# A change to a kernel

A Trainium2 kernel in Tile. Each change is traced through the code before it is run; then its result is given, and at the end why.

## The inputs

The reference program's inputs, by name, type and shape:

~~~text
x: float32 [2708, 512]
adj: int32 [2708, 2708]
L0_gnn_W_nb: float32 [512, 512]
L0_gnn_b_nb: float32 [512]
L0_gnn_W_line: float32 [512, 512]
L0_gnn_b_line: float32 [512]
L1_gnn_W_self: float32 [512, 512]
L1_gnn_b_self: float32 [512]
L1_gnn_W_nb: float32 [512, 512]
L1_gnn_b_nb: float32 [512]
L1_gnn_W_comb: float32 [1024, 512]
L1_gnn_b_comb: float32 [512]
L2_gnn_W: float32 [8, 512, 64]
L2_gnn_a: float32 [8, 128]
L3_gnn_W1: float32 [8, 512, 64]
L3_gnn_a1: float32 [8, 128]
L3_gnn_Wo: float32 [512, 512]
L3_gnn_ao: float32 [1024]
L3_gnn_lin1_w: float32 [512, 1024]
L3_gnn_lin1_b: float32 [1024]
L3_gnn_lin2_w: float32 [1024, 512]
L3_gnn_lin2_b: float32 [512]
~~~

## The kernel

This version passes the check below. Parts that the changes do not touch are left out, as marked.

~~~python
from contextlib import ExitStack, nullcontext
from itertools import chain
import concourse.bass as bass
import concourse.tile as tile
from concourse import mybir, bass_isa
from concourse.masks import make_identity
from concourse._compat import with_exitstack
F32 = mybir.dt.float32
F32R = mybir.dt.float32r
BF16 = mybir.dt.bfloat16
F8 = mybir.dt.float8e4
AF = mybir.ActivationFunctionType
OP = mybir.AluOpType
AX = mybir.AxisListType
PSUM = bass.MemoryType.PSUM
P = 128
D = 512
KD = D // P
EPS = 1e-5
ALPHA = 0.2
# ... lines 21 to 34 left out
):
    nc = tc.nc
    N = x.shape[0]
    NT = -(-N // P)
    FULL = N // P
    H, HO = l2_w.shape[0], l2_w.shape[2]
    HC = HO + 1
    FF = l3_lin1_w.shape[1]
    KF = FF // P
    def rows(t):
        return min(P, N - t * P)
    def bcast(vec, n):
        return bass.AP(tensor=vec.tensor, offset=vec.offset, ap=[[0, P], [1, n]])
    const = ctx.enter_context(tc.tile_pool(name="const", bufs=1))
    big = ctx.enter_context(tc.tile_pool(name="big", bufs=1))
    dram = ctx.enter_context(tc.tile_pool(name="dram", bufs=1, space=bass.MemoryType.DRAM))
    ident = const.tile([P, P], F32, name="ident")
    make_identity(nc, ident)
    identb = const.tile([P, P], BF16, name="identb")
    nc.vector.tensor_copy(identb, ident)
    G = 8
    ones = const.tile([P, P], F32, name="ones")
    nc.vector.memset(ones, 1.0)
    half = const.tile([P, 1], F32, name="half")
    nc.vector.memset(half, -0.5)
    iso = const.tile([P, NT], F32, name="iso")
    has = const.tile([P, NT], F32, name="has")
    rdeg = const.tile([P, NT], F32, name="rdeg")
    rkeep = const.tile([P, NT], F32, name="rkeep")
    dcol = const.tile([P, NT, H], F32, name="dcol")
    nc.vector.memset(dcol, 0.0)
    maskT = big.tile([P, NT, NT * P], F8, name="maskT")
    r0_dram = dram.tile([N, D], F32, name="r0_dram")
    x1_dram = dram.tile([N, D], F32, name="x1_dram")
    z1_dram = dram.tile([N, D], F32, name="z1_dram")
    x2_dram = dram.tile([N, D], F32, name="x2_dram")
# ... lines 71 to 76 stand in the diff
            if behind:
                tc.add_manual_dep(i, behind[0], mybir.DependencyInfo(
                    mybir.DependencyClass.NoSync, mybir.DependencyReason.DATA), reason="order")
            behind[:] = [i.name]
    def as_it_comes(ins):
        return ins
    def layer_norm(pool, y, n, dst, on_scalar=False):
        st = pool.tile([P, 6], F32, name="ln_st")
        nc.vector.bn_stats(st[:n], y)
        mv = pool.tile([P, 2], F32, name="ln_mv")
        nc.vector.bn_aggr(mv[:n], st[:n])
        rs = pool.tile([P, 1], F32, name="ln_rs")
        nc.vector.tensor_scalar(rs[:n], mv[:n, 1:2], EPS, None, op0=OP.add)
        nc.gpsimd.tensor_tensor(rs[:n], rs[:n], half[:n], OP.pow)
        if not on_scalar:
            nc.vector.tensor_scalar(dst, y, mv[:n, 0:1], rs[:n], op0=OP.subtract, op1=OP.mult)
            return
        nc.vector.scalar_tensor_tensor(mv[:n, 0:1], mv[:n, 0:1], -1.0, rs[:n], op0=OP.mult, op1=OP.mult)
        nc.scalar.activation(dst, y, AF.Identity, bias=mv[:n, 0:1], scale=rs[:n])
    def transposed(pool, psum, src, n, name, order=as_it_comes):
        ps = psum.tile([P, KD, P], F32, name="ps_tr")
        for k in range(KD):
            order(nc.tensor.transpose(ps[:, k, :n], src[:, k * P:(k + 1) * P], ident[:n, :n]))
        dst = pool.tile([P, KD, P], F32, name=name)
        nc.scalar.copy(dst[:, :, :n], ps[:, :, :n])
        return dst
    def transpose_weight(room, psum, dst, src):
        for ki in range(KD):
            wr = room[ki]
            nc.sync.dma_start(wr, src[ki * P:(ki + 1) * P, :])
            ps = psum.tile([P, KD, P], F32, name="ps_tr")
            for ko in range(KD):
                pe(nc.tensor.transpose(ps[:, ko, :], wr[:, ko * P:(ko + 1) * P], ident))
            nc.vector.tensor_copy(dst[:, :, ki * P:(ki + 1) * P], ps)
    fast = ctx.enter_context(ExitStack())
    ahead = fast.enter_context(tc.tile_pool(name="ahead", bufs=2))
    def weight_tile():
        return ahead.tile([P, KD, 2, D // 2 + H], F32, name="w", bufs=1)
# ... lines 115 to 125 left out
    def fetched(src, t, n, pool=ahead, name="rows", bufs=None):
        x_ = pool.tile([P, D], F32, name=name, bufs=bufs or (3 if pool is ahead else None))
        nc.sync.dma_start(x_[:n], src[t * P:t * P + n, :])
        return x_[:n]
# ... lines 130 to 139 left out
    wa = const.tile([P, 3, KD, 2, H], F32, name="wa")
    def leaky(dst, u):
        return nc.vector.scalar_tensor_tensor(dst, u, 0.01, u, op0=OP.mult, op1=OP.max)
    with ExitStack() as phase:
# ... lines 144 to 155 left out
        ps_tr = phase.enter_context(tc.tile_pool(name="ps_tr", bufs=2, space=PSUM))
        ps_mm = phase.enter_context(tc.tile_pool(name="ps_mm", bufs=1, space=PSUM))
        ps_a = phase.enter_context(tc.tile_pool(name="ps_a", bufs=4, space=PSUM))
        sums = lambda dtype=F32, shape=(P, D): ps_a.tile(list(shape), dtype, name="acc", tag="acc")
        sm = phase.enter_context(tc.tile_pool(name="l01", bufs=2))
        def bias(src):
            b = sm.tile([P, D], F32, name="bias", bufs=1)
            nc.scalar.dma_start(b, src)
            return b
        highs = {}
        def keep_y(t, n, pm):
            highs[t] = nc.scalar.copy(yH[:n, t, :], pm[:n])
# ... lines 168 to 173 stand in the diff
        HERE = NT - 8
        cuts = [(b, min(b + 4, NT)) for b in range(0, NT, 4)]
        cuts = cuts[-1:] + cuts[:-1]
        turns = [t for b in cuts for t in range(*b)]
        def load_mask(i, m):
            n = rows(turns[i])
            nc.gpsimd.dma_start(m[:n], adj[turns[i] * P:turns[i] * P + n, :], max_dma_last_dim=N * 2)
            return m
        def count(i, m):
            t, n = turns[i], rows(turns[i])
            nc.scalar.activation(m[:n], m[:n], AF.Sigmoid, bias=gate[:n], scale=STEP, accum_out=cnts[:n, t:t + 1])
        def place(i, m, places, part, of):
            n = rows(turns[i])
            c0, c1 = N * part // of, N * (part + 1) // of
            nc.vector.tensor_tensor_scan(places[:n, :c1 - c0], m[:n, c0:c1], over[:n].to_broadcast([n, c1 - c0]),
                                         places[:n, c0 - N * (part - 1) // of - 1:][:, :1] if part else -KEEP - 0.5,
                                         OP.add, OP.min)
            return nc.vector.tensor_mul(m[:n, c0:c1], m[:n, c0:c1], places[:n, :c1 - c0])
        def turn(i, m, psum, order=as_it_comes):
            t, n = turns[i], rows(turns[i])
            for g0 in range(0, NT, G):
                g1 = min(g0 + G, NT)
                ps = psum()
                for j in range(g0, g1):
                    w = rows(j)
                    order(nc.tensor.transpose(ps[:w, j - g0, :n], m[:n, j * P:j * P + w], identb[:n, :n]))
                parts = [(P, g0, min(g1, FULL))] + ([(rows(FULL), FULL, NT)] if g1 > FULL else [])
                for w, a, b in parts:
                    if a < b:
                        nc.scalar.activation(maskT[:w, a:b, t * P:t * P + n], ps[:w, a - g0:b - g0, :n], AF.Sign,
                                             saturate=False)
                yield
        def rows_of(src):
            return early(2, NT, lambda t: fetched(src, t, rows(t)))
        with ExitStack() as ph:
            st = ph.enter_context(tc.tile_pool(name="l0a", bufs=1))
            wnT, wlT = weight(), weight2
            room = [maskT[:, G + k, :4 * D].bitcast(F32) for k in range(2 * KD)]
            xs = rows_of(x)
            xTs = early(0, NT, lambda t, order=as_it_comes: transposed(ahead, ps_tr, xs(t), rows(t), "xT", order))
            transpose_weight(room[:KD], ps_tr, wnT, l0_w_nb)
            lows = {}
            for t in range(2):
                xT = xTs(t, order=pe)
                lows[t] = keep_y(t, P, product(xT, P, wnT, 0, pe))
            transpose_weight(room[KD:], ps_tr, wlT, l0_w_line)
            b_line = bias(bcast(l0_b_line, D))
            masks = early(1, HERE, lambda i: load_mask(i, st.tile([P, N], BF16, name="m", bufs=3)))
            masks(0)
            nc.gpsimd.memset(maskT[:, NT - 1, :], 0.0)
            nc.gpsimd.memset(maskT[:, :, N:], 0.0)
            counted = turned = 0
            for t in range(NT):
                n = rows(t)
                if t > 1:
                    lows[t] = keep_y(t, n, product(xTs(t, order=pe), n, wnT, 0, pe))
                xT = xTs(t)
                if t + 1 < NT:
                    xTs(t + 1, order=pe)
                while turned < counted - (t + 1 < NT):
                    for _ in turn(turned, masks(turned), lambda: sums(BF16, (P, G, P)), pe):
                        pass
                    turned += 1
                now = counted < min(HERE, -(-(t - 1) * HERE // (NT - 5)))
                if now:
                    m, places = masks(counted), st.tile([P, N // 2], BF16, name="places", bufs=1)
                    with tc.issue_after(highs[t].ins):
                        count(counted, m)
                    with tc.issue_after(lows[t].ins):
                        place(counted, m, places, 0, 2)
# ... lines 244 to 251 stand in the diff
                        place(counted, m, places, 1, 2)
                    counted += 1
        with ExitStack() as ph:
            st = ph.enter_context(tc.tile_pool(name="l0b", bufs=1))
            b_nb = bias(bcast(l0_b_nb, D))
            def kept(b, j):
                w = (b[1] - b[0]) * P
                kT = st.tile([P, 4 * P], F32R, name="kT", bufs=2)
                made = nc.scalar.activation(kT[:, :w], maskT[:, j, b[0] * P:b[0] * P + w], AF.Relu, scale=-1.0)
                return kT, made
            def other_masks():
                def room(i):
                    r = (ahead.tile([P, 2 * KD * (D + 2 * H)], BF16, name="w", tag="w", bufs=1) if i % 2 else
                         st.tile([P, 2 * KD * D], BF16, name="spare", tag="spare"))
                    m = r[:, :N]
                    load_mask(i, m)
                    return m, r[:, N:N + N // 4 + 1]
                got = {HERE: room(HERE)}
                for i in range(HERE, NT):
                    if i + 1 < NT:
                        got[i + 1] = room(i + 1)
                    m, places = got.pop(i)
# ... lines 274 to 284 left out
                    psum = (ps_mm.tile([P, G, P], BF16, name=f"pm{k % 2}") for k in range(3))
                    for _ in turn(i, m, lambda: next(psum)):
                        yield
                nc.vector.tensor_scalar(iso, cnts, 0.5, None, op0=OP.is_lt)
                nc.vector.tensor_scalar(rdeg, cnts, 1.0, None, op0=OP.max)
                nc.vector.reciprocal(rdeg, rdeg)
            def reciprocals(ts_):
                nc.vector.tensor_scalar(has[:, ts_], cnts[:, ts_], 0.5, None, op0=OP.is_gt)
                one = rkeep[:, ts_]
                nc.vector.tensor_scalar(one, cnts[:, ts_], KEEP, 1.0, op0=OP.min, op1=OP.max)
                nc.vector.reciprocal(one, one)
# ... lines 296 to 304 stand in the diff
                    nc.gpsimd.dma_start(x1_dram[t * P:t * P + n, :], u[:n])
                    yield
            wnb, wself = [], weight2
            acc = sm.tile([P, D], F32, name="u")
            bias1 = sm.tile([P, D], F32, name="bias1", bufs=1)
            def weights1():
                spare = st.tile([P, KD, D], F32, name="spare", tag="spare")
                first = weight()
                nc.sync.dma_start(bias1, bcast(l1_b_comb, D))
                for i, (w_in, b_in, wc, dst) in enumerate(((l1_w_self, l1_b_self, first, wself),
                                                           (l1_w_nb, l1_b_nb, spare, None))):
# ... lines 316 to 321 left out
                    if dst is None:
                        dst = weight()
                        wnb.append(dst)
                    for m in range(KD):
                        xT = transposed(ahead, ps_tr, fetched(w_in, m, P), P, "xT")
                        yield
                        nc.scalar.copy(dst[:, m, :], product(xT, P, wc, 1))
                        if i == 0 and m == 0:
                            nc.vector.tensor_scalar(acc, wc[:, 0, :], bc[:, 0:1], None, op0=OP.mult)
                        else:
                            nc.vector.scalar_tensor_tensor(acc, wc[:, m, :], bc[:, m:m + 1], acc,
                                                           op0=OP.mult, op1=OP.add)
                        yield
                pm = ps_mm.tile([P, D], F32, name="pm1")
                nc.tensor.matmul(pm, ones, acc, start=True, stop=True)
                nc.vector.tensor_add(bias1, pm, bias1)
                yield
            def vectors():
                spare = st.tile([P, KD, D], F32, name="spare", tag="spare")
                steps = [(layer, i, k) for layer in range(len(atts)) for i in range(2) for k in range(KD)]
                def load(s):
                    layer, i, k = steps[s]
                    w_src, w_view, a_srcs, heads = atts[layer]
                    ab, wr = spare[:, s // KD % 2, :], spare[:, 2 + s % 2, :]
# ... lines 346 to 351 left out
                for s, (layer, i, k) in enumerate(steps):
# ... lines 353 to 355 left out
                    nc.vector.tensor_reduce(wa[:, layer, k, i, :heads],
                                            wr.rearrange("p (h o) -> p h o", h=heads), AX.X, OP.add)
                    yield
            todo, both = iter(()), chain(other_masks(), weights1(), vectors())
            kT, nxt_made = kept(cuts[0], 0)
            for i, b in enumerate(cuts):
                ts_ = range(*b)
                pa = {t: sums() for t in ts_}
                for j in range(NT):
                    if j + 1 < NT:
                        nxt, nxt_made = kept(b, j + 1)
                    elif i + 1 < len(cuts):
                        nxt, nxt_made = kept(cuts[i + 1], 0)
                    for t in ts_:
                        for y in (yH, yL):
                            nc.tensor.matmul(pa[t], kT[:, (t - b[0]) * P:(t - b[0] + 1) * P], y[:, j, :],
                                             start=(j == 0 and y is yH), stop=(j == NT - 1 and y is yL))
                    kT = nxt
                    if j % 3:
                        next(todo, None)
                    with tc.issue_after(nxt_made.ins):
                        next(both, None)
                with tc.issue_after(nxt_made.ins):
                    reciprocals(slice(*b))
                us = {}
                for t in ts_:
                    n = rows(t)
                    us[t] = st.tile([P, D], F32, name=f"u{t - b[0]}")
                    nc.scalar.activation(us[t][:n], pa[t][:n], AF.Copy, scale=rkeep[:n, t:t + 1])
# ... lines 385 to 387 left out
            xs = rows_of(x1_dram)
            xTs = early(0, NT, lambda t: transposed(ahead, ps_tr, xs(t), rows(t), "xT"))
            for t in range(NT):
                n = rows(t)
                xT = xTs(t)
                keep_y(t, n, product(xT, n, wnb[0], 0))
# ... lines 394 to 396 left out
                pm = product(xT, n, wself, 1)
                u = sm.tile([P, D], F32, name="u")
                nc.vector.tensor_add(u[:n], pm[:n], bias1[:n])
                nc.gpsimd.dma_start(z1_dram[t * P:t * P + n, :], u[:n])
                next(todo, None)
        with ExitStack() as ph:
            st = ph.enter_context(tc.tile_pool(name="l1b", bufs=2))
            for t in range(NT):
                n = rows(t)
                x1 = fetched(x1_dram, t, n, st, "x1")
                z1 = fetched(z1_dram, t, n, st, "z1")
                pa = sums()
                for g0 in range(0, NT, G):
                    g1 = min(g0 + G, NT)
                    mf = st.tile([P, G, P], F32R, name="mf")
                    nc.scalar.copy(mf[:, :g1 - g0, :], maskT[:, g0:g1, t * P:(t + 1) * P])
                    for j in range(g0, g1):
                        for y in (yH, yL):
                            nc.tensor.matmul(pa, mf[:, j - g0, :], y[:, j, :],
                                             start=(j == 0 and y is yH), stop=(j == NT - 1 and y is yL))
                u = sm.tile([P, D], F32, name="u")
                nc.vector.scalar_tensor_tensor(u[:n], pa[:n], rdeg[:n, t:t + 1], z1, op0=OP.mult, op1=OP.add)
                nc.vector.scalar_tensor_tensor(u[:n], u[:n], 0.0, x1, op0=OP.max, op1=OP.add)
                layer_norm(sm, u[:n], n, u[:n])
                nc.gpsimd.dma_start(x2_dram[t * P:t * P + n, :], u[:n])
    late = fast.enter_context(tc.tile_pool(name="late", bufs=1))
    R2 = late.tile([P, NT, D], F32, name="R2")
    nc.gpsimd.memset(R2[:, NT - 1, :], 0.0)
    vcol = late.tile([P, NT + 2, H], F32, name="vcol")
    bcol = late.tile([P, NT, H], F32, name="bcol")
    parts_m = late.tile([P, NT, H, 3], BF16, name="parts_m")
    parts_c = late.tile([P, NT, H, 12], BF16, name="parts_c")
    for c in (parts_m, parts_c):
        nc.gpsimd.memset(c, 0.0)
    pairs_c = parts_c.rearrange("p t (q k) c -> p t q k c", k=2)
    pick_m = late.tile([P, 4, H], F32, name="pick_m")
    pick_c = late.tile([P, 4, 2, 2], F32, name="pick_c")
    for g in range(4):
        rows_m = ident[:, 32 * g:32 * g + 3 * H].rearrange("p (h i) -> p h i", i=3)
# ... lines 436 to 443 stand in the diff
    for c in (ucol, ecol, vcol, bcol):
        nc.gpsimd.memset(c, 0.0)
    rcs = late.tile([P, 2, H, 12], F32, name="rcs")
    okc = const.tile([P, 4], F32, name="okc")
    nc.vector.tensor_scalar(rdeg, iso, 0.0, None, op0=OP.is_equal, op1=OP.add, accum_out=okc[:, 3:4])
    expected = float(P * NT * (2 * H + 2))
    def split(pool, dst, src):
        rest = pool.tile([P, NT, H], F32, name="rest", bufs=1)[:, :src.shape[1], :src.shape[2]]
# ... lines 452 to 456 left out
    def project(name, source, layer, v_dram, cuts, turned=None, first=None):
        w_src, w_view, _, heads = atts[layer]
# ... lines 459 to 462 left out
                src = (w_src[4 * a:4 * a + 4, k * P:(k + 1) * P, :].rearrange("h p o -> p h o") if heads > 1 else
                       w_src[k * P:(k + 1) * P, a * D // 2:(a + 1) * D // 2].rearrange("p (h o) -> p h o", h=1))
                nc.scalar.dma_start(w[:, k, a, :D // 2].rearrange("p (h o) -> p h o", h=hh), src)
        nc.gpsimd.tensor_copy(w[:, :, :, D // 2:D // 2 + heads], wa[:, layer, :, :, :heads])
        with ExitStack() as ph:
            sm = ph.enter_context(tc.tile_pool(name=f"{name}_s", bufs=2))
            ps_tr = ph.enter_context(tc.tile_pool(name=f"{name}_ptr", bufs=2, space=PSUM))
            ps_v, ps_mm = (ph.enter_context(tc.tile_pool(name=f"{name}_{k}", bufs=2, space=PSUM))
# ... lines 471 to 496 stand in the diff
                if t + 1 < NT:
                    xTs(t + 1)
                pm = [ps_mm.tile([P, D // 2 + H], F32, name=f"pm{a}") for a in range(2)]
                twice = heads > 1 and t == LAST
                if twice:
                    nc.gpsimd.memset(xT[:, :, n:TWIN], 0.0)
                    nc.gpsimd.tensor_copy(xT[:, :, TWIN:TWIN + n], xT[:, :, :n])
                elif t == LAST:
                    nc.gpsimd.memset(R2[TWIN:2 * TWIN, LAST, :], 0.0)
                m = TWIN + n if twice else n
                for k in range(KD):
                    for a in range(2):
                        nc.tensor.matmul(pm[a][:m, :D // 2 + heads], xT[:, k, :m], w[:, k, a, :D // 2 + heads],
# ... lines 510 to 513 left out
                nc.vector.tensor_copy(d, pm[1][:n, D // 2:D // 2 + heads])
                b = bs[t] = sm.tile([P, H], F32, name="b")
                nc.vector.tensor_scalar(b[:n, :heads], pm[0][:n, D // 2:D // 2 + heads], -RANGE, RANGE,
                                        op0=OP.max, op1=OP.min)
                if twice:
                    for k in range(2):
                        at = slice(k * TWIN, k * TWIN + n)
                        d2 = pm[1][at, D // 2 + k:D // 2 + heads:2]
                        nc.scalar.activation(ecol[at, t, k::2], d2, AF.Exp, scale=ALPHA)
                        for i in range(2):
                            nc.scalar.activation(ucol[at, t, i::2], d2, AF.Exp, scale=1.0 - ALPHA)
                        for a in range(2):
                            view = lambda y: y.rearrange("p (h k o) -> p h k o", k=2, o=HO)[:, :, k]
                            nc.vector.tensor_mul(view(R2[at, t, a * D // 2:(a + 1) * D // 2]), view(pm[a][at, :D // 2]),
                                                 ecol[at, t, a * hh + k:(a + 1) * hh:2, None].to_broadcast([n, hh // 2, HO]))
                else:
                    nc.scalar.activation(ecol[:n, t, :heads], d, AF.Exp, scale=ALPHA)
                    nc.scalar.activation(ucol[:n, t, :heads], d, AF.Exp, scale=1.0 - ALPHA)
                with tc.issue_after(scaled[t - 1].ins) if first and t else nullcontext():
                    made = first(t) if first else None
                for a in range(0 if twice else 2):
                    to, src = R2[:n, t, a * D // 2:(a + 1) * D // 2], pm[a][:n, :D // 2]
                    if heads > 1:
                        with tc.issue_after(made.ins) if made else nullcontext():
                            scaled[t] = nc.vector.tensor_mul(to.rearrange("p (h o) -> p h o", h=hh),
                                                             src.rearrange("p (h o) -> p h o", h=hh),
                                                             ecol[:n, t, a * hh:(a + 1) * hh, None].to_broadcast([n, hh, HO]))
                    else:
                        scaled[t] = nc.scalar.activation(to, src, AF.Copy, scale=ecol[:n, t, 0:1])
                if heads > 1:
                    nc.scalar.activation(vcol[:n, t, :], b[:n, :], AF.Exp, scale=ALPHA - 1.0)
                    nc.gpsimd.tensor_scalar(bcol[:m, t, :], ucol[:m, t, :], -STEP * (1.0 + 2.0 ** -22), None,
                                            op0=OP.mult)
                a, z = next(c for c in cuts if c[0] <= t < c[1])
# ... lines 548 to 560 left out
            nc.vector.tensor_scalar(sq, sq, RANGE * RANGE, None, op0=OP.is_le, op1=OP.add,
                                    accum_out=okc[:, layer:layer + 1])
            return scaled
    class Weights:
        def __init__(self, stack, name, blocks, v_dram):
            self.blocks, self.v_dram = blocks, v_dram
            self.W = max(self.width(b) for b in range(len(blocks)))
            self.pool = stack.enter_context(tc.tile_pool(name=f"{name}_att", bufs=2))
        def width(self, b):
            return sum(rows(t) for t in range(*self.blocks[b]))
        def load(self, b, h):
            c0, w = self.blocks[b][0] * P, self.width(b)
            v = self.pool.tile([P, self.W], F32, name="v_bc", bufs=3 if self.W > 512 else 2)
            nc.sync.dma_start(v[:, :w], self.v_dram[h, c0:c0 + w].partition_broadcast(P))
            return v
        def weights(self, b, h, j, v):
            c0, w = self.blocks[b][0] * P, self.width(b)
# ... lines 578 to 581 left out
        def load_both(self, b, h0):
            c0, w = self.blocks[b][0] * P, self.width(b)
            v = weight_tile().rearrange("p k a c -> p (k a c)")
            for h, a, z in ((h0, 0, TWIN), (h0 + 1, TWIN, P)):
                nc.sync.dma_start(v[a:z, :w], self.v_dram[h, c0:c0 + w].partition_broadcast(z - a))
# ... lines 587 to 602 left out
    cuts = [-((-NT * i) // nb) for i in range(nb + 1)]
# ... lines 604 to 607 left out
    def heads_attention(name, att, as_rows, meanwhile={}):
        with ExitStack() as ph:
            ps_o = ph.enter_context(tc.tile_pool(name=f"{name}_po", bufs=4, space=PSUM))
            ps_d = ph.enter_context(tc.tile_pool(name=f"{name}_pd", bufs=1, space=PSUM))
            ps_t = ph.enter_context(tc.tile_pool(name=f"{name}_pt", bufs=2, space=PSUM))
            sm = ph.enter_context(tc.tile_pool(name=f"{name}_sm", bufs=2))
# ... lines 614 to 625 left out
            def folded(dT, pick):
                m = pick.shape[1]
                ps = ps_t.tile([P, 512], F32, name="ps_t")
# ... lines 629 to 631 left out
            def masks(b, p):
                c00 = att.blocks[b][0] * P
                got = {}
# ... lines 635 to 644 left out
                    nc.vector.tensor_copy(rcs[:, b].rearrange("p h (g t) -> p t g h", g=4), got["ps"])
# ... lines 646 to 652 left out
            def finish(b, h0, p, pair, oT, last):
                t0, t1 = att.blocks[b]
                nt = t1 - t0
                feats, w = slice(h0 * HO, (h0 + 2) * HO), att.width(b)
                got = {}
# ... lines 658 to 663 left out
                def divide():
                    sums, r = got["sums"], rcs[:, b, h0:h0 + 2, :]
                    rc = sm.tile([P, 2, 12], F32, name="rc")
                    by = rc.rearrange("p k (g t) -> p t g k", g=4)
                    nc.vector.tensor_mul(by, sums[:, :, :, :, 1],
                                         vcol[:, t0:t0 + 12, h0:h0 + 2].rearrange("p (g t) k -> p t g k", g=4))
                    nc.vector.tensor_add(by, by, sums[:, :, :, :, 0])
                    nc.vector.tensor_add(rc, rc, r)
                    nc.vector.tensor_scalar(rc, rc, 1e-30, None, op0=OP.max)
                    nc.vector.reciprocal(r, rc)
                def turn(a0):
                    ps = got[a0] = ps_t.tile([P, 512], F32, name="ps_t").rearrange("p (t c) -> p t c", c=P)
                    for t in range(a0, min(a0 + 4, nt)):
                        n = rows(t0 + t)
                        pe(nc.tensor.transpose(ps[:n, t - a0, :], oT[:, a0 // 4, (t - a0) * P:(t - a0) * P + n], ident))
                def store(a0):
                    a1, full, ps = min(a0 + 4, nt), min(t1, FULL) - t0, got[a0]
                    o = (att.pool.tile([P, att.W], F32, name="e", bufs=5)[:, :KD * P].rearrange("p (t c) -> p t c", t=KD)
                         if last else ahead.tile([P, KD, P], F32, name="xT"))
                    for n, a, z in [(P, a0, min(a1, full)), (rows(NT - 1), max(a0, full), a1)]:
                        if a >= z:
                            continue
                        nc.scalar.copy(o[:n, a - a0:z - a0], ps[:n, a - a0:z - a0])
                        r0 = (t0 + a) * P
                        rows_ = o_dram[r0:r0 + (z - a - 1) * P + n, feats]
# ... lines 689 to 692 left out
                def spread():
                    ps = ps_t.tile([P, 512], F32, name="ps_t")
                    pe(nc.tensor.transpose(ps[:12 * H, :P], rcs[:, b].rearrange("p h t -> p (h t)"), ident))
                    r = late.tile([P, D], F32, name="spare", bufs=2)[:12 * H, :P]
                    nc.scalar.copy(r, ps[:12 * H, :P])
# ... lines 698 to 711 left out
            order = [*range(10), LAST, *range(10, LAST)]
            for r, (b, h0) in enumerate(runs):
                w = att.width(b)
# ... lines 715 to 722 left out
                for i_, j in enumerate(order):
                    if j == LAST:
# ... lines 725 to 743 left out
                for i, (c0, c1) in enumerate(parts):
                    nc.scalar.copy(oT[:, i, :c1 - c0], po[i][:, :c1 - c0])
# ... lines 746 to 753 left out
            for j in sorted(todo):
                for step in todo[j]:
                    step()
    def elu(pool, dst, src, n, w):
        e = pool.tile([P, D], F32, name="spare", bufs=2)
        nc.vector.tensor_scalar(e[:n, :w], src, 0.0, None, op0=OP.min)
        nc.scalar.activation(e[:n, :w], e[:n, :w], AF.Exp)
        nc.vector.tensor_scalar(dst, src, 0.0, None, op0=OP.max)
        nc.vector.scalar_tensor_tensor(dst, e[:n, :w], -1.0, dst, op0=OP.add, op1=OP.add)
# ... lines 763 to 776 stand in the diff
            o = ahead.tile([P, D], F32, name="rows", bufs=3).rearrange("p (k n) -> p k n", k=KD)
            rc = (ahead.tile([P, KD, P], F32, name="xT") if t0 < 2 else
# ... lines 779 to 785 stand in the diff
                w = sum(rows(t) for t in range(c0, c1))
                to, cols = slice((c0 - t0) * P, (c0 - t0) * P + w), slice((c0 - a) * P, (c0 - a) * P + w)
                with tc.issue_after(loads[-1].ins) if loads else nullcontext():
                    loads.append(nc.sync.dma_start(
                        o[:, :, to], oT_dram[b].rearrange("(k p) n -> p k n", p=P)[:, :, cols]))
                for q in range(2):
                    with tc.issue_after(loads[-1].ins):
                        loads.append(nc.sync.dma_start(
                            rc[HO * q:HO * q + HO, :, to],
                            rc_dram[b].rearrange("(k q) n -> q k n", q=2)[q, :, cols].partition_broadcast(HO)))
        w = sum(rows(t) for t in range(t0, t1))
        nc.vector.tensor_mul(o[:, :, :w], o[:, :, :w], rc[:, :, :w])
        nc.scalar.activation(rc[:, :, :w], o[:, :, :w], AF.Exp)
        nc.vector.tensor_scalar(rc[:, :, :w], rc[:, :, :w], 1.0, -1.0, op0=OP.min, op1=OP.add)
        nc.vector.scalar_tensor_tensor(o[:, :, :w], o[:, :, :w], 0.0, rc[:, :, :w], op0=OP.max, op1=OP.add)
        return o
    class Last:
        def __init__(self, ph, tag, flat, pool=None):
            self.ps_l = ph.enter_context(tc.tile_pool(name=f"{tag}ps_l4", bufs=3 if pool else 2, space=PSUM))
            self.sm = sm = ph.enter_context(tc.tile_pool(name=f"{tag}sm4", bufs=2))
            self.pool = pool
            ends = (0, KD * FF, KD * FF + KF * D, KD * FF + KF * D + KD * 512)
            self.lin1, self.lin2, self.hT = (flat[:, a:b].rearrange("p (k f) -> p k f", k=k)
                                             for a, b, k in zip(ends[:-1], ends[1:], (KD, KF, KD)))
            self.b1 = sm.tile([P, KF], F32, name="b1", bufs=1)
            self.b2 = sm.tile([P, D], F32, name="b2", bufs=1)
        def load(self, behind=None):
            with tc.issue_after(behind.ins) if behind else nullcontext():
                nc.gpsimd.dma_start(self.lin1, l3_lin1_w.rearrange("(k p) f -> p k f", p=P))
                nc.gpsimd.dma_start(self.lin2, l3_lin2_w.rearrange("(k p) f -> p k f", p=P))
# ... lines 816 to 818 left out
        def finish(self, sums, den, w, t0, t1):
            sm, hT = self.sm, self.hT
            rc = sm.tile([P, 512], F32, name="rc", bufs=1)
            nc.vector.reciprocal(rc[:, :w], den)
            for k in range(KD):
                nc.vector.tensor_mul(hT[:, k, :w], sums[k], rc[:, :w])
# ... lines 825 to 827 left out
            for c0 in range(t0, t1, 2):
                yield from self.mlp(c0, min(c0 + 2, t1), hT[:, :, (c0 - t0) * P:])
        def mlp(self, t0, t1, h):
            sm = self.sm
            w = sum(rows(t) for t in range(t0, t1))
            if self.pool:
                gT = weight().rearrange("p k (f n) -> p (k f) n", n=2 * P)
            else:
                gT = sm.tile([P, KF, 2 * P], F32, name="gT", bufs=1)
            x3s = {}
            for t in range(t0, t1):
                n = rows(t)
                x3s[t] = fetched(x3_dram, t, n, self.pool or sm)
                nc.gpsimd.tensor_add(x3s[t], x3s[t], self.b2[:n])
            for f in range(KF):
                pl = self.ps_l.tile([P, 512], F32, name="pl")
                for k in range(KD):
                    nc.tensor.matmul(pl[:, :w], self.lin1[:, k, f * P:(f + 1) * P], h[:, k, :w],
                                     start=(k == 0), stop=(k == KD - 1))
# ... lines 847 to 864 stand in the diff
        ps_n = ph.enter_context(tc.tile_pool(name="ps_n4", bufs=1, space=PSUM))
        ps_d = ph.enter_context(tc.tile_pool(name="ps_d4", bufs=1, space=PSUM))
        todo = iter(())
        for b, (t0, t1) in enumerate(quads):
            w = att.width(b)
            v = att.load(b, 0)
            pn = [ps_n.tile([P, 512], F32, name=f"pn{k}") for k in range(KD)]
            acc = last.sm.tile([P, 512], F32, name="acc")
            for j in range(NT):
# ... lines 874 to 879 left out
                else:
                    nc.vector.scalar_tensor_tensor(acc[:, :w], e[:, :w], ecol[:, j, 0:1], acc[:, :w],
                                                   op0=OP.mult, op1=OP.add)
                if b == 1 and j == 4:
                    last.take = nc.values_load(bad[0:1, 0:1], min_val=0, max_val=1)
                if 1 < j and (b + 1 < len(quads) or j < 16):
                    next(todo, None)
# ... lines 887 to 889 left out
            sums = [last.hT[:, k, :w] for k in range(KD)]
            for k in range(KD):
                if k % 2:
                    nc.vector.tensor_copy(sums[k], pn[k][:, :w])
                else:
                    nc.scalar.copy(sums[k], pn[k][:, :w])
            den = ps_d.tile([P, 512], F32, name="den")
            nc.tensor.matmul(den[:, :w], ones, acc[:, :w], start=True, stop=True)
            left, todo = todo, last.finish(sums, den[:, :w], w, t0, t1)
            if b + 1 == len(quads):
                next(todo)
                next(todo)
# ... lines 902 to 905 left out
    vd = [dram.tile([heads, N], F32, name=f"v_dram{i}") for i, heads in enumerate((H, H, 1))]
# ... lines 907 to 914 left out
    lin = ph4.enter_context(tc.tile_pool(name="lin", bufs=1)).tile([P, KD * FF + KF * D + KD * 512], F32, name="lin")
    scaled = project("p4", None, 2, vd[2], quads, elu_turned)
    bad = const.tile([1, 1], mybir.dt.int32, name="bad")
    with tc.tile_pool(name="okp", bufs=1, space=PSUM) as pp, tc.tile_pool(name="oks", bufs=1) as sp:
# ... lines 919 to 921 left out
        nc.vector.tensor_reduce(good, pk[0:1, :], AX.X, OP.add)
        nc.vector.tensor_scalar(bad, good, expected, None, op0=OP.not_equal)
    last = Last(ph4, "", lin, ahead)
    last.load(scaled[12])
    last_attention(ph4, att, last)
    fast.close()
    def general(ctx):
# ... lines 929 to 941 left out
        with tc.tile_pool(name="gmask", bufs=2) as lp, tc.tile_pool(name="gps_tb", bufs=2, space=PSUM) as ps_tb:
            for t in range(NT):
                n = rows(t)
                nc.sync.dma_start(xa[:n, t, :], x2_dram[t * P:t * P + n, :])
                m = lp.tile([P, N], BF16, name="m")
                nc.gpsimd.dma_start(m[:n], adj[t * P:t * P + n, :], max_dma_last_dim=N * 2)
                nc.vector.tensor_scalar(m[:n], m[:n], 0.0, iso[:n, t:t + 1], op0=OP.is_gt, op1=OP.max)
                nc.vector.tensor_scalar(m[:n], m[:n], 1.0 - NO, NO, op0=OP.mult, op1=OP.add)
                for j in range(NT):
                    w = rows(j)
                    ps = ps_tb.tile([P, P], BF16, name="ps_tb")
                    nc.tensor.transpose(ps[:w, :n], m[:n, j * P:j * P + w], identb[:n, :n])
                    nc.vector.tensor_copy(maskT[:w, j, t * P:t * P + n], ps[:w, :n], saturate=False)
        def norm_and_keep(sm, t, n):
            layer_norm(sm, xa[:n, t, :], n, xa[:n, t, :])
            nc.scalar.dma_start(x3_dram[t * P:t * P + n, :], xa[:n, t, :])
        def elu_before(sm, t, n):
            elu(sm, xa[:n, t, :], xa[:n, t, :], n, D)
        def project(name, before, w_src, w_view, a_srcs, heads):
            o = D // heads
            with ExitStack() as ph:
                wp = ph.enter_context(tc.tile_pool(name=f"g{name}_w", bufs=1))
                sm = ph.enter_context(tc.tile_pool(name=f"g{name}_s", bufs=3))
                ps_tr = ph.enter_context(tc.tile_pool(name=f"g{name}_ptr", bufs=2, space=PSUM))
                ps_mm = ph.enter_context(tc.tile_pool(name=f"g{name}_pmm", bufs=2, space=PSUM))
# ... lines 967 to 975 left out
                for t in range(NT):
                    n = rows(t)
                    before(sm, t, n)
                    xT = transposed(sm, ps_tr, xa[:n, t, :], n, "xT")
                    pm = ps_mm.tile([P, D], F32, name="pm")
# ... lines 981 to 999 left out
        class Attention:
# ... lines 1001 to 1007 left out
            def width(self, b):
                return sum(rows(t) for t in range(*self.blocks[b]))
            def row_max(self, b, h):
                t0, t1 = self.blocks[b]
                w = self.width(b)
                cols = slice(t0 * P, t0 * P + w)
# ... lines 1014 to 1020 left out
                for c0 in range(t0, t1, 4):
                    c1 = min(c0 + 4, t1)
                    ps = self.ps_t.tile([P, 4, P], F32, name="ps_t")
# ... lines 1024 to 1032 left out
            def ahead(self, b, h):
# ... lines 1034 to 1038 left out
            def shifts(self, b):
                t0, t1 = self.blocks[b]
# ... lines 1041 to 1060 left out
                for c0 in range(0, nt, 4):
                    c1 = min(c0 + 4, nt)
                    ps = self.ps_t.tile([P, 4, P], F32, name="ps_t")
# ... lines 1064 to 1069 left out
            def load_shifts(self, b, h):
                t0, _ = self.blocks[b]
# ... lines 1072 to 1076 left out
            def weights(self, b, h, j, bc):
                t0, _ = self.blocks[b]
# ... lines 1079 to 1087 left out
        def heads_attention(name, add):
            with ExitStack() as ph:
                ps_t = ph.enter_context(tc.tile_pool(name=f"g{name}_pt", bufs=2, space=PSUM))
                ps_o = ph.enter_context(tc.tile_pool(name=f"g{name}_po", bufs=2, space=PSUM))
                sm = ph.enter_context(tc.tile_pool(name=f"g{name}_sm", bufs=2))
                nb = 3
                cuts = [(NT * i) // nb for i in range(nb + 1)]
                att = Attention(ph, name, H, list(zip(cuts[:-1], cuts[1:])), ps_t)
                def main(b, h, bc, meanwhile):
                    t0, t1 = att.blocks[b]
# ... lines 1098 to 1112 left out
                    for c0 in range(t0, t1, 4):
                        c1 = min(c0 + 4, t1)
                        ps = ps_t.tile([P, 4, P], F32, name="ps_t")
# ... lines 1116 to 1119 left out
                        for n, a, e_ in ((P, c0, min(c1, FULL)), (rows(NT - 1), max(c0, FULL), c1)):
# ... lines 1121 to 1124 left out
                            rc = sm.tile([P, 4, 1], F32, name="rc")
# ... lines 1126 to 1148 left out
        with ExitStack() as ph:
            ps_t = ph.enter_context(tc.tile_pool(name="gps_t4", bufs=1, space=PSUM))
# ... lines 1151 to 1181 left out
_OUTS = [((2708, 512), "float32")]
def kernel(**inputs):
# ... lines 1184 to 1200 left out
    got = tuple(r.results[0][f"out_{i}_dram"] for i in range(len(_OUTS)))
    return got[0]
~~~

## The check

Each version is built for the chip and then run in the instruction-level simulator with its race detector on. The run must end, and the outputs must be finite and agree with the reference within bounds. A version can fail by a data race, a semaphore race, a deadlock, NaN or inf, wrong values, a read of memory that it has not written, or a refusal by the build. The simulator fills memory that was never written with NaN and refuses most reads of bytes that still belong to an earlier tile. Tile gives a tile its slot at its first write; tiles of one tag take their slots in the order in which the code first writes them, while other ready work may be reordered; a deadlock over slots is found when the kernel is built.

## Change 1, to the kernel above

~~~diff
--- before.py
+++ after.py
@@ -71,6 +71,10 @@
     x3_dram = dram.tile([N, D], F32, name="x3_dram")
     o_dram = dram.tile([N, D], F32, name="o_dram")
     oT_dram, rc_dram = [], []
+    few = N - (NT - 1) * P
+    groups4 = const.tile([P, 32], F32, name="groups4")
+    nc.vector.tensor_reduce(groups4, ident.rearrange("p (g n) -> p n g", g=4), AX.X, OP.add)
+    assert few <= 32
     behind = []
     def pe(ins):
         for i in ins.ins if isinstance(ins.ins, tuple) else (ins.ins,):
@@ -168,6 +172,15 @@
             return nc.vector.tensor_sub(yL[:n, t, :], pm[:n], yH[:n, t, :].bitcast(F32))
         def product(xT, n, w, which, order=as_it_comes):
             pm = ps_mm.tile([P, D], F32, name=f"pm{which}")
+            if n == few and order is as_it_comes:
+                nc.gpsimd.memset(xT[:, :, n:32], 0.0)
+                for k in range(KD):
+                    nc.tensor.matmul(pm[32 * k:32 * k + 32], xT[:, k, :32], w[:, k, :], start=True, stop=True)
+                u = sm.tile([P, D], F32, name="u")
+                nc.scalar.copy(u, pm)
+                pm = sums()
+                nc.tensor.matmul(pm[:few], groups4[:, :few], u, start=True, stop=True)
+                return pm
             for k in range(KD):
                 order(nc.tensor.matmul(pm[:n], xT[:, k, :n], w[:, k, :], start=(k == 0), stop=(k == KD - 1)))
             return pm
@@ -244,8 +257,7 @@
                 pm = product(xT, n, wlT, 1, pe)
                 u = sm.tile([P, D], F32, name="u")
                 nc.vector.tensor_add(u[:n], pm[:n], b_line[:n])
-                leaky(u[:n], u[:n])
-                low = nc.vector.tensor_add(u[:n], u[:n], xs(t))
+                low = leaky(u[:n], u[:n])
                 nc.gpsimd.dma_start(r0_dram[t * P:t * P + n, :], u[:n])
                 if now:
                     with tc.issue_after(low.ins):
@@ -296,9 +308,10 @@
             def finish(ts_, us):
                 for t in ts_:
                     n, u = rows(t), us[t]
-                    r0 = fetched(r0_dram, t, n)
+                    r0, x0 = fetched(r0_dram, t, n), fetched(x, t, n)
                     nc.vector.tensor_add(u[:n], u[:n], b_nb[:n])
                     leaky(u[:n], u[:n])
+                    nc.vector.tensor_add(r0, r0, x0)
                     yield
                     nc.vector.scalar_tensor_tensor(u[:n], u[:n], has[:n, t:t + 1], r0, op0=OP.mult, op1=OP.add)
                     layer_norm(sm, u[:n], n, u[:n])
@@ -436,8 +449,7 @@
         rows_c = ident[:, 32 * g:32 * g + 12].rearrange("p (k q i) -> p k q i", k=2, q=2)
         nc.vector.tensor_reduce(pick_m[:, g], rows_m, AX.X, OP.add)
         nc.vector.tensor_reduce(pick_c[:, g], rows_c, AX.X, OP.add)
-    LAST, TWIN, few = NT - 1, 32, rows(NT - 1)
-    assert few <= TWIN
+    LAST, TWIN = NT - 1, 32
     nc.sync.dma_start(maskT[TWIN:TWIN + few, LAST, :N], maskT[:few, LAST, :N])
     ucol = late.tile([P, NT, H], F32, name="ucol")
     ecol = late.tile([P, NT, H], F32, name="ecol")
@@ -471,26 +483,20 @@
                            for k in (("pv", "pmm") if first else ("pmm", "pv")))
             if not first:
                 ps_v, ps_mm = ps_mm, ps_v
-            width = max(z - a for a, z in cuts) * P
             xs = early(1, NT, lambda t: source(sm, t, rows(t)))
             xTs = early(0, NT, lambda t: transposed(ahead, ps_tr, xs(t), rows(t), "xT"))
             if turned:
                 cuts_ = [(t, t + 1) for t in range(3)] + [(t, min(t + 2, NT)) for t in range(3, NT, 2)]
                 parts = early(2, len(cuts_), lambda i: ready[i] if i in ready else turned(sm, *cuts_[i]))
                 xTs = lambda t: parts(t if t < 3 else (t - 3) // 2 + 3)[:, :, ((t - 3) % 2 if t > 2 else 0) * P:][:, :, :P]
-            vrows, bs, scaled = {}, {}, {}
+            bs, scaled = {}, {}
             def keep_v(t):
                 n = rows(t)
-                a, z = next(c for c in cuts if c[0] <= t < c[1])
-                if t == a:
-                    vrows[a] = sm.tile([heads, width], F32, name="vrow", bufs=1)
-                vrow = vrows[a]
+                vrow = sm.tile([heads, P], F32, name="vrow")
                 ps = ps_v.tile([P, P], F32, name="ps_v")
                 nc.tensor.transpose(ps[:heads, :n], bs[t][:n, :heads], ident[:n, :n])
-                nc.scalar.activation(vrow[:, (t - a) * P:(t - a) * P + n], ps[:heads, :n], AF.Exp, scale=ALPHA - 1.0)
-                if t == z - 1:
-                    cols = slice(a * P, a * P + (z - 1 - a) * P + n)
-                    nc.sync.dma_start(v_dram[:, cols], vrow[:, :cols.stop - cols.start])
+                nc.scalar.activation(vrow[:, :n], ps[:heads, :n], AF.Exp, scale=ALPHA - 1.0)
+                nc.scalar.dma_start(v_dram[:, t * P:t * P + n], vrow[:, :n])
             for t in range(NT):
                 n = rows(t)
                 xT = xTs(t)
@@ -763,14 +769,16 @@
     def plain(sm, t, n):
         return fetched(x2_dram, t, n)
     def summed(sm, t, n):
-        o, x2 = fetched(o_dram, t, n), fetched(x2_dram, t, n, late, "spare", 2)
+        o = fetched(o_dram, t, n) if t < 2 else fetched(o_dram, t, n, sm, "o", 3)
+        x2 = fetched(x2_dram, t, n, late, "spare", 2)
         b = next(i for i, (a, z) in enumerate(blocks) if a <= t < z)
         by_head = o.rearrange("p (h c) -> p h c", h=H)
         nc.vector.tensor_mul(by_head, by_head, rcs[:n, b, :, t - blocks[b][0], None].to_broadcast([n, H, HO]))
         nc.vector.tensor_add(o, o, x2)
-        layer_norm(late, o, n, o, on_scalar=True)
-        nc.gpsimd.dma_start(x3_dram[t * P:t * P + n, :], o)
-        return o
+        x3 = o if t < 2 else ahead.tile([P, D], F32, name="rows", bufs=3)[:n]
+        layer_norm(late, o, n, x3, on_scalar=True)
+        nc.gpsimd.dma_start(x3_dram[t * P:t * P + n, :], x3)
+        return x3
     loads, ready = [], {}
     def elu_turned(sm, t0, t1):
         if t0 < 3:
@@ -779,7 +787,7 @@
                   late.tile([P, D], F32, name="spare", bufs=2).rearrange("p (k n) -> p k n", k=KD))
         else:
             o = lin[:, -KD * 1024:].rearrange("p (i k n) -> p i k n", i=4, k=KD)[:, t0 // 2 % 4]
-            rc = sm.tile([P, KD, 2 * P], F32, name="rc2")
+            rc = lin[:, :KD * 1024].rearrange("p (i k n) -> p i k n", i=4, k=KD)[:, t0 // 2 % 4]
         for b, (a, z) in enumerate(blocks):
             c0, c1 = max(a, t0), min(z, t1)
             if c0 < c1:
@@ -847,18 +855,34 @@
                 nc.scalar.activation(gT[:, f, :w], pl[:, :w], AF.Relu, bias=self.b1[:, f:f + 1])
                 if f % 2:
                     yield
-            for t in range(t0, t1):
+            def end(t, n, pl):
+                y = (self.pool or sm).tile([P, D], F32, name="xT")
+                nc.vector.tensor_add(y[:n], pl[:n], x3s[t])
+                layer_norm(sm, y[:n], n, y[:n])
+                (nc.sync if t1 == NT else nc.gpsimd).dma_start(out[t * P:t * P + n, :], y[:n])
+            held = None
+            for t in sorted(range(t0, t1), key=rows):
                 n = rows(t)
                 pl = self.ps_l.tile([P, 512], F32, name="pl")
+                if n == few and self.pool:
+                    nc.gpsimd.memset(gT[:, :, w:w - n + 32], 0.0)
+                    for f in range(KF):
+                        g = 32 * (f % 4)
+                        nc.tensor.matmul(pl[g:g + 32], gT[:, f, (t - t0) * P:(t - t0) * P + 32], self.lin2[:, f, :],
+                                         start=(f < 4), stop=(f >= KF - 4))
+                    held = t, n, self.pool.tile([P, D], F32, name="xT")
+                    nc.scalar.copy(held[2], pl)
+                    continue
                 for f in range(KF):
                     nc.tensor.matmul(pl[:n], gT[:, f, (t - t0) * P:(t - t0) * P + n], self.lin2[:, f, :],
                                      start=(f == 0), stop=(f == KF - 1))
                     if f == KF // 2 - 1:
+                        if held:
+                            got = self.ps_l.tile([P, 512], F32, name="pl")
+                            nc.tensor.matmul(got[:few], groups4[:, :few], held[2], start=True, stop=True)
+                            end(*held[:2], got)
                         yield
-                y = (self.pool or sm).tile([P, D], F32, name="xT")
-                nc.vector.tensor_add(y[:n], pl[:n], x3s[t])
-                layer_norm(sm, y[:n], n, y[:n])
-                (nc.sync if t1 == NT else nc.gpsimd).dma_start(out[t * P:t * P + n, :], y[:n])
+                end(t, n, pl)
                 yield
     quads = [(t, min(t + 4, NT)) for t in range(0, NT, 4)]
     def last_attention(ph, att, last):
~~~

### Trace

**Step 1. Hunks in order.**
- Constants: `few`, `groups4` [128, 32] in `const`, written by one `tensor_reduce`.
- `product`: for `n == few` in the default order, four matmuls into 32-partition slices of `pm`, a copy to an `sm` tile "u", and a fold into an "acc" bank.
- Layer 0 line pass: `low` becomes the `leaky` instruction, and x is no longer added.
- `finish`: a second "rows" tile `x0`, added into `r0`.
- `few` leaves the `LAST, TWIN` line.
- `keep_v`: `vrow` is [heads, 128] per tile, stored from the scalar queue.
- `summed`: from t = 2, `o` is in `sm` tag "o" (3 slots) and the result in "rows".
- `elu_turned`: `rc` moves from tile "rc2" to the front of `lin`.
- `mlp`: `end`, `held`, sorted tiles, quadrant matmuls for the short tile.

**Step 2. groups4.** N = 2708 gives NT = 22, so `few = 2708 - 2688 = 20`. The view "p (g n) -> p n g" has 4 × 32 = 128 columns; summing g leaves 1 where p % 32 == n. `ident` is already filled. `groups4[:, :20]` as lhsT adds partitions n, 32+n, 64+n and 96+n into row n, which is the wanted fold.

**Step 3. Which product calls take the new path?** In layer 0 both calls for t = 21 pass `pe`, so they stay ordinary. In `weights1`, n = P. Only the x1 loop at t = 21 takes it, twice: `product(xT, n, wnb[0], 0)` and `product(xT, n, wself, 1)`.

Columns 0:20 of xT come from `nc.scalar.copy(dst[:, :, :n], ...)` and 20:32 from the memset, so all 32 lhsT columns are written. xT is SBUF, which GpSimd may write. The outputs start at PSUM partitions 0, 32, 64 and 96, the column positions the Trainium skill's TensorE page allows.

**Step 4. Does `start=True` four times in one bank lose data?** The Trainium skill's PSUM page says `first_mm` clears bits, not data, over the bank and only the quadrants written. Each matmul writes its own quadrant once. All use 128 rows, so there is one row tile; that page lets different column tiles share a bank. The copy `nc.scalar.copy(u, pm)` then reads 128 written partitions. The fold writes `pm[:few]`, and the callers read only `[:n]` with n = 20.

**Step 5. Slots of that path.** "acc" has 4 banks. The last cut's four `pa` tiles were copied out by `us[t]` before this loop, so at t = 21 banks come free. Banks still total 2 + 2 + 4 = 8. "u" has 2 slots and is taken in code order: product's u, product's u, the caller's u; each is released by a matmul or a DMA that needs nothing later. `acc` of `weights1` also holds one "u" slot, but its last reader `nc.tensor.matmul(pm, ones, acc, ...)` belongs to `both`, which makes the weights used here.

**Step 6. The moved residual.** `r0_dram` now holds leaky only; `finish` adds x before `scalar_tensor_tensor(... r0 ...)`. The sum is leaky + x, then has·u + that, as before. `leaky` returns its instruction, so `low.ins` exists, and it is on Vector as the old one was.

**Step 7. Can "rows" (3 slots) deadlock with r0 and x0 live together?** The worst place is the x1 loop, where the last cut's `finish` may still run. The lookahead takes rows 0, 1, 2 and 3 before `finish` is first advanced, so r0(16) needs row 1's slot and x0(16) needs row 2's. Row 2 is released by the PE transposes of t = 2, which stand later in the code.

Those transposes need row 2 (loaded) and a `ps_tr` bank, freed by a scalar copy. Neither depends on the Vector add of r0 and x0. Tile may place them first. Row 4, behind x0 in tag order, waits on row 3 or on x0; x0 ends with the add. A middle trip, with r0(17) and x0(17) behind row 5, repeats this. No cycle forms. Beside `weights1`, each fetched w_in row is transposed at once, and for its slot it waits on nothing in `finish` except the releases of r0 and x0.

**Step 8. keep_v.** For t = 0 columns 0:128 are stored, for t = 21 columns 2688:2708; together they cover every column the old block store did. `vrow` has 2 slots by `bufs=2`. `v_dram` is a tile of the `dram` pool, so Tile orders the broadcast loads after these writes, whichever queue issues them. The removed names `width` and `vrows` could be read only in lines left out; the printed lines show no other use.

**Step 9. summed.** For t = 0 and 1 nothing moves. For t = 2, `o` is a fetched tile in `sm`, and `x3` is first written by the activation in `layer_norm(..., on_scalar=True)`, then stored and transposed: written before read on all n rows. The third "rows" slot serves t = 2; t = 3 waits for t = 0's transposes and store, both earlier. "o" costs 6144 bytes and `vrow` shrinks; the total cannot be formed from the printed lines.

**Step 10. lin halves.** `rc` covers floats 0:4096, `o` the last 4096. `weight().rearrange("p k (f n) -> p (k f) n", n=2 * P)` must hold KF × 256; if a weight is [P, 4, 512], KF = 8, FF = 1024 and `lin` is 10240 floats, so `o` starts at 6144. The regions are disjoint, and a larger FF only separates them further.

The suspicion is the lin1 load, which overwrites 0:4096 and carries only `issue_after(scaled[12])`. It is traced after `project`, on the same tile `lin`, so Tile adds the write-after-read waits on every rc reader. Four sub-slots rotate by `t0 // 2 % 4` (1, 2, 3, 0); reuse is ordered likewise. Both DMA halves fill 64 + 64 partitions before the multiply.

**Step 11. mlp.** The only pair with the short tile is c0 = 20; sorting gives 21, then 20. w = 148, so the memset covers 148:160 and the lhsT reads 128:160, all written. With KF = 8, f = 0..3 start quadrants 0..3 and f = 4..7 accumulate; the interleaved groups never share a quadrant.

`held` copies 128 written partitions. At t = 20, f = 3, `got` takes a "pl" bank: three banks hold the short `pl`, the open `pl` and `got`. "xT": held, y(21), then y(20), which waits for held's fold matmul, already issued. `x3s[21]` was fetched above. In `general`, `self.pool` is None, so the ordinary path runs.

**Step 12. Weighing.** No fault was found. The riskiest new access is the rc region under lin1, closed by Tile's tracking of the one `lin` tile; next is the quadrant accumulation, closed by the per-quadrant zero region. What remains open is SBUF space in `summed`'s phase and the unseen lines. The forecast is that the version passes.

Verdict before the run: it passes the check (chance of passing: 82 in 100).

### Result

The version passed the check. It also gave the right result on a Trainium2 chip.

## Why change 1 passed

A near version read memory that it had not written, or went out of bounds:

~~~text
RuntimeError: Attempt to read data for psum tensor pl_18911 (id: 749) accessed memory that's potentially conflicting with
  - pl_18836 (line 870, id: 740)
  - pl_18893 (line 855, id: 746)
~~~

From that version to this one (the hunks that bear on the fault; 6 others are left out):

~~~diff
--- before.py
+++ after.py
@@ -870,7 +866,8 @@
                 pl = self.ps_l.tile([P, 512], F32, name="pl")
                 if n == few and self.pool:
+                    nc.gpsimd.memset(gT[:, :, w:w - n + 32], 0.0)
                     for f in range(KF):
                         g = 32 * (f % 4)
-                        nc.tensor.matmul(pl[g:g + n], gT[:, f, (t - t0) * P:(t - t0) * P + n], self.lin2[:, f, :],
+                        nc.tensor.matmul(pl[g:g + 32], gT[:, f, (t - t0) * P:(t - t0) * P + 32], self.lin2[:, f, :],
                                          start=(f < 4), stop=(f >= KF - 4))
                     held = t, n, self.pool.tile([P, D], F32, name="xT")
~~~

The easiest place to break is the short tile in `mlp`. `nc.scalar.copy(held[2], pl)` reads all 128 partitions, so all four quadrants of `pl` must be written in full.

Here each quadrant gets `pl[g:g + 32]` from lhsT columns 128:160. Columns 148:160 are filled by `nc.gpsimd.memset(gT[:, :, w:w - n + 32], 0.0)`, since w = 148 and n = 20. Thus 4 × 32 = 128 partitions are written.

The near version wrote `pl[g:g + n]` with no memset: 4 × 20 = 80 partitions, leaving 48 with whatever earlier `pl` tiles left in the bank. The message fits: the read of `pl_18911` conflicts with `pl_18836` and `pl_18893`, tiles of the same tag. The reader is likely that copy, as the message does not name the instruction. The rule comes from the check and the message: most reads of bytes that still belong to an earlier tile are refused.

On a chip (not run), the near version's 48 rows would meet zeros in `groups4[:, :few]`, so finite leftovers would add nothing. The Trainium skill's PSUM page says a matmul leaves the data of a quadrant's inactive partitions untouched.

The trace in hindsight. Step 11 decided it: it counted "the memset covers 148:160 and the lhsT reads 128:160, all written" and "`held` copies 128 written partitions", which is what the near version lacked. Step 4 made the same count for `product`. Step 12 ranked the `rc` region under the `lin1` load as riskiest; that is a ranking, and its closure stands.



Steps 5, 7, 9 and 10 leaned partly on left-out lines: where `finish` is driven, the SBUF total, and the shape of `weight()`, which step 10 states as a condition. The pass settles for the build and simulator that space suffices, that the "rows" tag does not deadlock and that the `lin` regions do not clash.

To carry over. When a short tile's matmuls are spread over PSUM quadrants and one copy then reads the whole bank, count the partitions written against the partitions read. Check too that the padding columns of the stationary operand are filled.
